# A change to a kernel

A Trainium2 kernel in raw Bass. Each change is traced through the code before it is run; then its result is given, and at the end why.

## The inputs

From the reference program:

~~~python
kernel_name = 'mk_decoder_preln_d4_seqx_r8_fec6e7'
~~~

The reference program's inputs, by name, type and shape:

~~~text
x: float32 [8, 256, 128]
ctx_1024: float32 [8, 512, 128]
mask_SxS2_bf1: bool [256, 512]
mask_BxS2_ik0: int32 [8, 512]
L0_attn_w_qkv: float32 [128, 3072]
L0_attn_w_out: float32 [1024, 128]
L0_attn_b_out: float32 [128]
L0_xattn_Wq: float32 [128, 128]
L0_xattn_bq: float32 [128]
L0_xattn_Wk: float32 [128, 128]
L0_xattn_bk: float32 [128]
L0_xattn_Wv: float32 [128, 128]
L0_xattn_bv: float32 [128]
L0_xattn_Wo: float32 [128, 128]
L0_xattn_bo: float32 [128]
L0_ffn_gate_w: float32 [8, 128]
L0_ffn_w13_weight: float32 [8, 512, 128]
L0_ffn_w2_weight: float32 [8, 128, 256]
L1_attn_Wq: float32 [128, 128]
L1_attn_bq: float32 [128]
L1_attn_Wk: float32 [128, 128]
L1_attn_bk: float32 [128]
L1_attn_Wv: float32 [128, 128]
L1_attn_bv: float32 [128]
L1_xattn_Wq: float32 [128, 128]
L1_xattn_bq: float32 [128]
L1_xattn_Wk: float32 [128, 128]
L1_xattn_bk: float32 [128]
L1_xattn_Wv: float32 [128, 128]
L1_xattn_bv: float32 [128]
L1_ffn_W_r: float32 [128, 128]
L1_ffn_W_k: float32 [128, 128]
L1_ffn_W_v: float32 [128, 128]
L1_ffn_mu_r: float32 [128]
L1_ffn_mu_k: float32 [128]
L2_attn_W_qkv: float32 [128, 384]
L2_attn_b_qkv: float32 [384]
L2_attn_W_proj: float32 [128, 128]
L2_attn_b_proj: float32 [128]
L2_xattn_Wq: float32 [128, 128]
L2_xattn_bq: float32 [128]
L2_xattn_Wk: float32 [128, 128]
L2_xattn_bk: float32 [128]
L2_xattn_Wv: float32 [128, 128]
L2_xattn_bv: float32 [128]
L2_xattn_Wo: float32 [128, 128]
L2_xattn_bo: float32 [128]
L2_ffn_clip_x: float32 [1]
L2_ffn_clip_down: float32 [1]
L2_ffn_w_gate: float32 [352, 128]
L2_ffn_w_up: float32 [352, 128]
L2_ffn_w_down: float32 [128, 352]
L3_attn_W_q: float32 [128, 128]
L3_attn_b_q: float32 [128]
L3_attn_W_k: float32 [128, 128]
L3_attn_b_k: float32 [128]
L3_attn_W_v: float32 [128, 128]
L3_attn_b_v: float32 [128]
L3_attn_W_o: float32 [128, 128]
L3_attn_b_o: float32 [128]
L3_xattn_Wq: float32 [128, 128]
L3_xattn_Wk: float32 [128, 128]
L3_xattn_Wv: float32 [128, 128]
L3_xattn_Wo: float32 [128, 128]
L3_xattn_Wg: float32 [128, 128]
L3_xattn_bg: float32 [128]
L3_ffn_qweights: int32 [6, 128, 128]
L3_ffn_scales: float32 [6, 128, 8]
L3_ffn_biases: float32 [6, 128]
L3_ffn_lora_a: float32 [6, 32, 128]
L3_ffn_lora_b: float32 [6, 128, 32]
L3_ffn_ln_gamma: float32 [3, 128]
L3_ffn_ln_beta: float32 [3, 128]
~~~

## The kernel

This version passes the check below. Parts that the changes do not touch are left out, as marked.

~~~python
from contextlib import ExitStack
import numpy as np
import concourse.bass as bass
from concourse import mybir
F32 = mybir.dt.float32
BF16 = mybir.dt.bfloat16
U8 = mybir.dt.uint8
I32 = mybir.dt.int32
ALU = mybir.AluOpType
ACT = mybir.ActivationFunctionType
X = mybir.AxisListType.X
ENG = mybir.EngineType
P = 128
B, S, SC, D = 8, 256, 512, 128
T = B * S
TC = B * SC
NT = 512
H, DH = 16, 8
PAIRS = H // 2
NPROD = 6
PRODUCTS = ((0, 0, 3), (3, 1, 2), (5, 2, 1))
ROW_MASK = NPROD * DH
ROW_MAX = ROW_MASK + 1
ROWS = ROW_MAX + 2
NEG = -1e30
FLOOR = -1e25
# ... lines 27 to 30 left out
GROUPS = H // 4
HALF = PAIRS // 2
# ... lines 33 to 35 left out
NE, NI = 8, 256
# ... lines 37 to 42 left out
        self.sem = ctx.enter_context(nc.semaphore(name))
        self.base = 0
    def at(self, n):
        return n + self.base
    def advance(self, n):
        self.base += n
class Signals(dict):
    def __init__(self, ctx, nc):
        self.ctx, self.nc = ctx, nc
    def __missing__(self, name):
        self[name] = Signal(self.ctx, self.nc, name)
        return self[name]
    def advance(self, **counts):
        for name, n in counts.items():
            self[name].advance(n)
class Core:
    pass
def setup(nc, ctx, io):
    c = Core()
    c.nc, c.io = nc, io
    def sb(name, shape, dt):
        return ctx.enter_context(nc.sbuf_tensor(name, shape, dt))
    c.xT = sb("xT", [P, T], F32)
    c.xn = sb("xn", [P, T], F32)
    c.mean_w = sb("mean_w", [P, P], F32)
    c.ident = sb("ident", [P, P], F32)
    c.ident_b = sb("ident_b", [P, P], BF16)
    c.consts = sb("consts", [P, CONST_W], F32)
    c.mask_b = sb("mask_b", [P, MASK_W], BF16)
    c.q_stack = [sb(f"q_stack{i}", [P, PAIRS, S], BF16) for i in range(2)]
    c.k_stack = [sb(f"k_stack{i}", [P, PAIRS, SC], BF16) for i in range(2)]
    c.v_pad = [sb(f"v_pad{i}", [P, SC // P, H, VW], F32) for i in range(2)]
# ... lines 75 to 81 stand in the diff
    c.sig = Signals(ctx, nc)
    c.q_scratch = nc.dram_tensor("q_scratch", [P, NPROD, T], BF16).ap()
    c.k_scratch = nc.dram_tensor("k_scratch", [P, NPROD, TC], BF16).ap()
    return c
ATT_W = 3 * P + P + 4 + P + P + 1
C_IDENT, C_EPS = 0, P
C_DEN = C_EPS + 1
C_HEAD = C_DEN + 60
C_SUM = C_HEAD + 2 * P
C_MAGIC = C_SUM + 32
C_HSUM = C_MAGIC + 1
CONST_W = C_HSUM + 64
SHIFTS = (0, 2, 1, 8, 4, 32, 16, 128, 64)
NS = len(SHIFTS)
SU = 64
PAD = max(SHIFTS)
MASK_W = 2 * SC + 4 * S + 6 * P + 2 * NS * SU + B * SU
ARENA_W = 26 * 1024
class Carver:
    def __init__(self, c, start=0):
        self.c, self.at = c, start
    def f32(self, *shape):
        n = int(np.prod(shape))
# ... lines 105 to 107 left out
        return fold(v, shape)
# ... lines 109 to 116 left out
def fold(v, shape):
    if len(shape) == 1:
        return v
    names = "abcdef"[:len(shape)]
    return v.rearrange(f"p ({' '.join(names)}) -> p {' '.join(names)}", **{n: k for n, k in zip(names, shape)})
# ... lines 122 to 125 left out
def keep_clock(c, pe, n, bank=7, width=NT):
    for _ in range(n):
        pe.matmul(c.ps[:, bank, 0:width], c.ident_b[:, :], c.mask_b[:, 0:width], start=True, stop=True, skip_group_check=True)
def norm_variance(c, pe, square, out):
    for j in range(4):
        mm = c_matmul(pe, out[:, j:j + 1], square[:, j * P:(j + 1) * P], c.mean_w[:, 0:1])
# ... lines 132 to 134 left out
        mm = c_matmul(pe, out[:, j * P:(j + 1) * P], rstd[:, j:j + 1].to_broadcast([P, P]), c.ident[:, :])
# ... lines 136 to 194 left out
    def advance(self):
        self.c.sig.advance(ln_mean=4, ln_centred=4, ln_square=4, ln_var=4, ln_std=4, ln_rstd=4, ln_spread=4, ln_scaled=4)
# ... lines 197 to 259 left out
    first = FirstLoads(c)
# ... lines 261 to 272 left out
            sp.wait_ge(g["made"].sem, g["made"].at(4))
# ... lines 274 to 298 left out
                pool.memset(c.v_pad[i][:, :, :, :], 0.0).then_inc(g["cleared"].sem, 1)
            for i in range(2):
                pool.memset(c.q_stack[i][:, :, :], 1.0).then_inc(g["made"].sem, 1)
                pool.memset(c.k_stack[i][:, :, :], 1.0).then_inc(g["made"].sem, 1)
            pool.wait_ge(g["cleared"].sem, g["cleared"].at(2))
            for i in range(2):
                pool.memset(c.v_pad[i][:, :, :, DH:DH + 1], 1.0).then_inc(g["made"].sem, 1)
    norm.advance()
    g.advance(x_in0=16, x_in1=16, x_in2=16, x_in3=16, consts_in=16, mean_made=1, cleared=2, made=6)
def make_masks(c, pool):
    g, first = c.sig, FirstLoads(c)
    pool.wait_ge(g["loaded"].sem, g["loaded"].at(96))
    pool.tensor_scalar(c.mask_b[:, :], first.masks, -1.0, -NEG, ALU.add, ALU.mult).then_inc(g["made"].sem, 1)
    pool.tensor_scalar(c.kmask_b[:, :], first.kmask, 0.0, NEG, ALU.is_equal, ALU.mult).then_inc(g["made"].sem, 1)
def linear_attention(c):
    nc, g, ps = c.nc, c.sig, c.ps
# ... lines 315 to 326 left out
    through = cv.f32(NB, P)
    folded = cv.f32(P)
    sm = c.small
# ... lines 330 to 347 left out
    with nc.Block() as block:
        @block.gpsimd
        def _(pool):
            pool.memset(cbd[:, :, :], 0.0).then_inc(g["cleared"].sem, 1)
            make_masks(c, pool)
            def step(it, par, front, back):
                s = it * 2 + par
                for t in range(2 if front else 0):
                    pool.wait_ge(g["q_recip"].sem, g["q_recip"].at(s * 2 + t + 1))
                    pool.tensor_tensor(heads(qtok[par][:, t, :]), heads(qtok[par][:, t, :]),
                                       qrec[t].unsqueeze(2).to_broadcast([P, XH, XDH]), ALU.mult).then_inc(g["q_soft"].sem, 1)
            steps(ENG.Pool, step)
        @block.tensor
        def _(pe):
            pe.wait_ge(g["weights_in"].sem, g["weights_in"].at(16))
            def step(it, par, front, back):
# ... lines 364 to 366 left out
                prv = 1 - par
# ... lines 368 to 428 left out
                        mm.then_inc(g["through"].sem, 1)
# ... lines 430 to 435 left out
                    mm.then_inc(g["fold"].sem, 1)
# ... lines 437 to 440 left out
        def _(act):
            def step(it, par, front, back):
# ... lines 443 to 466 left out
                        act.wait_ge(g["through"].sem, g["through"].at(b * 2 + u + 1))
# ... lines 468 to 474 left out
                        act.wait_ge(g["fold"].sem, g["fold"].at(s))
# ... lines 476 to 478 left out
        def _(dve):
            def step(it, par, front, back):
# ... lines 481 to 483 left out
                prv = 1 - par
# ... lines 485 to 532 left out
            dve.wait_ge(g["cleared"].sem, g["cleared"].at(1))
            steps(ENG.DVE, step)
    g.advance(weights_in=16, cleared=1, loaded=96, made=2)
# ... lines 536 to 541 left out
W_BV, W_BQ, W_BK, W_BO = 3 * P, 4 * P, 4 * P + 1, 4 * P + 2
# ... lines 543 to 546 left out
A_SUMMED = 0
A_V = A_SUMMED + GROUPS * T
A_REST = A_V + (TC // P) * P
# ... lines 550 to 561 left out
STORES = 16 * len(PRODUCTS)
# ... lines 563 to 565 left out
def store_parts(c, eng, which, nk, t0, t1, sem):
    qpart, kpart = split_parts(c, nk)
    part, scratch, step = (qpart, c.q_scratch, 2 * S) if which == "q" else (kpart, c.k_scratch, 2 * nk)
    at = slice(t0 * step, t1 * step)
    for r, a, count in PRODUCTS:
        if which == "q":
            src = part[:, a, at].unsqueeze(1).to_broadcast([P, count, (t1 - t0) * step])
        else:
            src = part[:, 0:count, at]
        eng.dma_start(scratch[:, r:r + count, at], src).then_inc(sem, 16)
class Program:
    def __init__(self, sync, tensor, scalar, vector, gpsimd, advance, parts=0, values=0, norm=None):
        self.sync, self.tensor, self.scalar, self.vector, self.gpsimd = sync, tensor, scalar, vector, gpsimd
        self.advance, self.parts, self.values, self.norm = advance, parts, values, norm
def gate_tiles(c):
    return Carver(c, A_GATE).f32(T // NT, NT)
def project(c, slot, name, nk, from_ctx, key_mask, begun=False, gated=False):
    nc, g, ps = c.nc, c.sig, c.ps
# ... lines 584 to 587 left out
    vt = fold(c.arena[:, A_V:A_REST], (TC // P, P))
# ... lines 589 to 607 left out
    first = 1 + max(units.index(x) for x in [("q", 0)] + [("k", u) for u in range(NKU)])
# ... lines 609 to 620 left out
        sp.wait_ge(g["parts"].sem, g["parts"].at(first))
# ... lines 622 to 624 left out
        for hf in range(2):
            load_stacks(c, sp, 0, hf, 0, 0, nk, 0 if key_mask else None)
    def tensor(pe):
        def free(kind, n):
            m = used.index((kind, n))
            if m >= 5:
                before, k = used[m - 5]
# ... lines 632 to 684 left out
        keep_clock(c, pe, PARTS_WAIT, bank=bank_of(kind, n))
    def scalar(act):
        def second(n):
            x, u = units[n]
            part = qpart if x == "q" else kpart
            act.wait_ge(g["rest"].sem, g["rest"].at(n + 1))
            act.activation(part[:, 1, u * NT:(u + 1) * NT], rest[:, n % 4, :], ACT.Identity).then_inc(g["part1"].sem, 1)
        def unit(x, u):
            n = units.index((x, u))
            part, bias = (qpart, W_BQ) if x == "q" else (kpart, W_BK)
# ... lines 695 to 727 left out
    def vector(dve):
        bv = w[:, W_BV:W_BV + P].unsqueeze(1)
        def subtract(x, u):
            n = units.index((x, u))
            part, bias = (qpart, W_BQ) if x == "q" else (kpart, W_BK)
            if n >= 4:
                dve.wait_ge(g["parts"].sem, g["parts"].at(n - 3))
# ... lines 735 to 737 left out
        def values(u):
# ... lines 739 to 742 left out
                   .then_inc(g["v_kept"].sem, 1)
# ... lines 744 to 747 left out
                mm.then_inc(g["v_kept"].sem, 1)
# ... lines 749 to 773 left out
    def gpsimd(pool):
        for n, (x, u) in enumerate(units):
            part, s = qpart if x == "q" else kpart, slice(u * NT, (u + 1) * NT)
            pool.wait_ge(g["part1"].sem, g["part1"].at(n + 1))
            pool.tensor_tensor(part[:, 2, s], rest[:, n % 4, :], part[:, 1, s], ALU.subtract).then_inc(g["parts"].sem, 1)
    def advance():
        norm.advance()
        n = len(units)
        g.advance(qk_proj=n, v_proj=nv, part0=n, rest=n, part1=n, parts=n, v_kept=nv, stored_first=2 * STORES)
        g[f"loaded{slot}"].advance(16)
        if from_ctx:
            g.advance(**{f"ctx_in{t}": 16 for t in TS})
        if gated:
            g.advance(gate_in=4, gate_out=4)
    return Program(sync, tensor, scalar, vector, gpsimd, advance, len(units), nv, norm)
def load_stacks(c, sp, par, hf, q_at, k_at, nk, key_mask_at=None):
    sem = c.sig[f"stacked{par}{hf}"].sem
    prs = slice(HALF * hf, HALF * hf + HALF)
    for e in range(2):
        for stack, scratch, at, m in ((c.q_stack, c.q_scratch, q_at, S), (c.k_stack, c.k_scratch, k_at, nk)):
            sp.dma_start(stack[par][64 * e:64 * e + ROW_MASK, prs, 0:m],
                         scratch[:, :, bass.ds(at, m)].rearrange("(q e d) r t -> e (d r) q t", e=2, d=DH)[e, :, prs, :]).then_inc(sem, 16)
        if key_mask_at is not None:
            sp.dma_start(c.k_stack[par][64 * e + ROW_MASK:64 * e + ROW_MASK + 1, prs, 0:nk],
                         c.kmask_b[prs, bass.ds(key_mask_at, S)]).then_inc(sem, 16)
class AttendBuffers:
    def __init__(self, c, wide):
        sm = c.small
        self.summed = fold(c.arena[:, A_SUMMED:A_V], (GROUPS, T))
        self.vt = fold(c.arena[:, A_V:A_REST], (TC // P, P))
        cv = Carver(c, A_REST)
        self.probs = [cv.f32(2 * NT if wide else NT) for _ in range(8)]
        self.maxrow = [c.max_rows[:, i * S:i * S + S] for i in range(2)]
        self.junk = [sm[:, at:at + NT // 2].bitcast(BF16) for at in (352, 656)]
        self.mx = [fold(sm[:, 32 * i:32 * i + 32], (2, 2, 2, HALF)) for i in range(2)]
        self.m3 = [fold(sm[:, 64 + 48 * i:64 + 48 * i + 48], (2, 2, HALF, 3)) for i in range(2)]
# ... lines 810 to 815 stand in the diff
    if unrolled:
        for it in range(1, B // 2):
            body(it, 0, True, True, True)
            body(it, 1, True, True, True)
    else:
        with nc.Fori(1, B // 2, 1, engines=[engine]) as it:
            body(it, 0, True, True, True)
            body(it, 1, True, True, True)
    body(B // 2, 0, False, True, True)
def attend_transfers(c, buf, sp, nk, key_mask, made):
    g = c.sig
    def load(b, hf):
        if b > 1:
            sp.wait_ge(g["logits"].sem, g["logits"].at((b - 2) * H + H // 2 * (hf + 1)))
            sp.wait_ge(g["stored_q"].sem, g["stored_q"].at(STORES))
            sp.wait_ge(g[f"stored_k{b // 2}"].sem, g[f"stored_k{b // 2}"].at(STORES))
        load_stacks(c, sp, b % 2, hf, b * S, b * nk, nk, b * S if key_mask else None)
    def place(s, hf):
        sp.wait_ge(g["turned_out"].sem, g["turned_out"].at(s * 2 + hf + 1))
        for e in range(2):
            sp.dma_start(c.q_stack[s % 2][64 * e + ROW_MAX:64 * e + ROWS, HALF * hf:HALF * hf + HALF, :],
                         buf.maxrow[hf][8 * e:8 * e + 8, :]).then_inc(g[f"max_placed{hf}"].sem, 16)
    for hf in range(2):
        load(1, hf)
# ... lines 840 to 842 left out
    sp.wait_ge(g["parts"].sem, g["parts"].at(made.parts))
    if early:
        store_parts(c, sp, "k", nk, 1, 2, g["stored_k1"].sem)
        place(0, 1)
    store_parts(c, sp, "q", nk, 1, B // 2, g["stored_q"].sem)
    if not early:
        store_parts(c, sp, "k", nk, 1, 2, g["stored_k1"].sem)
        place(0, 0)
        place(0, 1)
    for s in range(1, B + 1):
# ... lines 853 to 857 left out
        if 2 <= k < 4:
            store_parts(c, sp, "k", nk, k, k + 1, g[f"stored_k{k}"].sem)
# ... lines 860 to 863 left out
    for hf in range(2):
        sp.wait_ge(g[f"max_placed{hf}"].sem, g[f"max_placed{hf}"].at(32 * B))
def attend_split(c, buf, pool, s, hf, par):
    g = c.sig
    n = buf.nm[par][:, hf, :, :, :].rearrange("p e t r -> p t e r")
    part = buf.parts[par][:, hf, :, :, :, :]
    ones = buf.ones.unsqueeze(1).unsqueeze(1).to_broadcast([P, 2, 2, HALF])
    pool.wait_ge(g["row_max"].sem, g["row_max"].at(s * 2 + hf + 1))
    pool.tensor_tensor(part[:, :, :, 0, :], n, ones, ALU.mult).then_inc(g["max_rounded"].sem, 1)
    pool.wait_ge(g["max_rounded"].sem, g["max_rounded"].at(s * 2 + hf + 1))
    pool.tensor_tensor(part[:, :, :, 1, :], n, part[:, :, :, 0, :], ALU.subtract).then_inc(g["negmax"].sem, 1)
def attend_pool(c, buf, pool, nch, made, causal=False):
    g = c.sig
    pool.memset(buf.ones, 1.0).then_inc(g["cleared"].sem, 1)
    pool.wait_ge(g["cleared"].sem, g["cleared"].at(1))
    pool.wait_ge(g["v_kept"].sem, g["v_kept"].at(made.values))
    def step(it, par, front, back, before):
# ... lines 881 to 883 left out
        for i in range(H):
            if front and i == (4 if causal else 0):
                if before:
                    pool.wait_ge(g["summed"].sem, g["summed"].at((s - 1) * GROUPS))
                pool.tensor_copy(c.v_pad[par][:, 0:nch, :, 0:DH],
                                 buf.vt[:, bass.ds(s * (SC // P), nch), :].rearrange("p c (h d) -> p c h d", h=H))\
                    .then_inc(g["v_padded"].sem, 1)
            if back and causal:
                pool.wait_ge(g["probs"].sem, g["probs"].at((s - 1) * H + i + 1))
                diag = buf.probs[i % 8][:, 0:3 * P].rearrange("p (a n) -> p a n", a=3)[:, 0::2, :]
                pool.affine_select(diag, diag, [[0, 2], [1, P]], ALU.is_ge, 0.0, 0, -1).then_inc(g["masked"].sem, 1)
# ... lines 895 to 900 left out
def turn_max(c, buf, pe, hf, s, par, first, kept):
    g = c.sig
    if kept is not None:
        pe.wait_ge(g["summed_out0"].sem, g["summed_out0"].at(kept))
    pe.wait_ge(g["negmax"].sem, g["negmax"].at(s * 2 + hf + 1))
    if not first:
        pe.wait_ge(g["turned_out"].sem, g["turned_out"].at((s - 1) * 2 + hf + 1))
    for t in range(2):
        mm = pe.transpose(turned_max(c, hf)[:, t * P:(t + 1) * P],
                          buf.parts[par][:, hf, t, :, :, :].rearrange("p e a r -> p (e a r)"), c.ident_b[:, :])
    mm.then_inc(g["turned"].sem, 1)
def keep_max(c, buf, act, s, hf, first):
    g = c.sig
    placed = g[f"max_placed{hf}"]
    act.wait_ge(g["turned"].sem, g["turned"].at(s * 2 + hf + 1))
    if not first:
        act.wait_ge(placed.sem, placed.at(s * 32))
    act.activation(buf.maxrow[hf][0:16, :], turned_max(c, hf), ACT.Identity).then_inc(g["turned_out"].sem, 1)
def attend_halves(c, pe, i, it, s, par, front, back, loads):
    g = c.sig
    hf = i // (H // 2)
    if front:
        stacked = g[f"stacked{par}{hf}"]
        pe.wait_ge(stacked.sem, stacked.at(it * (16 * loads) + 16 * loads))
    if back:
        placed = g[f"max_placed{hf}"]
        pe.wait_ge(placed.sem, placed.at(s * 32))
def sum_waits(c, pe, grp, b, first, front, ready="probs"):
    g = c.sig
    pe.wait_ge(g[ready].sem, g[ready].at(b * H + 4 * grp + 4))
    if grp == 0:
        pe.wait_ge(g["v_padded"].sem, g["v_padded"].at(b + 1))
    if not (first and grp < 2):
        out = g[f"summed_out{grp % 2}"]
# ... lines 935 to 952 stand in the diff
            if not (first and par == 0 and n < 2):
                pe.wait_ge(g["maxed"].sem, g["maxed"].at(s * NSCORE + n - 1))
            e, pr = i % 2, i // 2
            pe.matmul(ps[:, t, :], c.q_stack[par][64 * e:64 * e + ROW_MAX, pr, t * P:(t + 1) * P],
                      c.k_stack[par][64 * e:64 * e + ROW_MAX, pr, :], start=True, stop=True, skip_group_check=True)\
              .then_inc(g["scores"].sem, 1)
        def logit_mask(i, half, rows, first):
            r, m = slice(64 * rows, 64 * rows + 64), M_XT + 2 * S * half
            return pe.matmul(ps[:, 2 + 2 * (i % 2) + half, :], c.ident_b[r, :], c.mask_b[r, m:m + 2 * S],
                             start=first, stop=False, skip_group_check=True)
        def logit_half(i, half, prv):
            e, pr = 1 - i % 2, i // 2
            bank = 2 + 2 * (i % 2) + half
            for ch in (2 * half, 2 * half + 1):
                mm = pe.matmul(ps[:, bank, (ch % 2) * S:(ch % 2 + 1) * S],
# ... lines 968 to 976 stand in the diff
                               buf.probs[i % 8][:, piece * S:(piece + 1) * S], start=(piece == 0),
                               stop=(piece == nch - 1), skip_group_check=True)
            if piece == nch - 1:
                mm.then_inc(g["summed"].sem, 1)
# ... lines 981 to 1026 stand in the diff
        act.activation(c.small[:, 648:649], c.consts[:, C_EPS:C_EPS + 1], ACT.Exp)
        def keep(grp, b):
            act.wait_ge(g["summed"].sem, g["summed"].at(b * GROUPS + grp + 1))
            act.activation(buf.summed[:, grp, bass.ds(b * S, S)], ps[:, 6 + grp % 2, 0:S], ACT.Identity)\
               .then_inc(g[f"summed_out{grp % 2}"].sem, 1)
# ... lines 1032 to 1088 stand in the diff
    buf = AttendBuffers(c, False)
    nch = S // P
    LOADS = 6 if key_mask else 4
    NSCORE = H // 2
    scale = DH ** -0.5
    M = M_CAUSAL
    def sync(sp):
        attend_transfers(c, buf, sp, S, key_mask, made)
    def gpsimd(pool):
        attend_pool(c, buf, pool, nch, made, True)
    def tensor(pe):
        def mask_bank(bank, m):
            out, rhs = ps[:, bank, 0:3 * P], c.mask_b[:, m:m + 3 * P]
            out, rhs = (v.rearrange("p (a n) -> p a n", a=3)[:, 0::2, :] for v in (out, rhs))
            pe.matmul(out, c.ident_b[:, :], rhs, start=True, stop=False, skip_group_check=True)
        def score_mask(pr, s, par, first):
            if not (first and par == 0 and pr < 2):
                pe.wait_ge(g["maxed"].sem, g["maxed"].at(s * NSCORE + pr - 1))
            for e in range(2):
                mask_bank(2 * (pr % 2) + e, M)
        def scores(i, part, par):
            e, pr = i % 2, i // 2
            bank = 2 * (pr % 2) + e
            q = c.q_stack[par][64 * e:64 * e + ROW_MAX, pr, :]
            k = c.k_stack[par][64 * e:64 * e + ROW_MAX, pr, :]
            if part == 0:
                pe.matmul(ps[:, bank, 0:P], q[:, 0:P], k[:, 0:P], start=False, stop=True, skip_group_check=True)
            else:
                mm = pe.matmul(ps[:, bank, P:3 * P], q[:, P:S], k[:, 0:S], start=False, stop=True, skip_group_check=True)
                if e:
                    mm.then_inc(g["scores"].sem, 1)
        def logit_bank(i, b, first):
            if not (first and i < 2):
                pe.wait_ge(g["probs"].sem, g["probs"].at(b * H + i - 1))
            elif gated and i == 0:
                pe.wait_ge(g["gate_out"].sem, g["gate_out"].at(T // NT))
        def logits(i, part, prv):
            e, pr = 1 - i % 2, i // 2
# ... lines 1127 to 1131 left out
            else:
                pe.matmul(ps[:, bank, S:S + P], k[:, P:S], q[:, P:S], start=True, stop=True, skip_group_check=True)\
                  .then_inc(g["logits"].sem, 1)
        def sum_piece(grp, piece, b, par, first, front=True):
            if piece == 0:
                sum_waits(c, pe, grp, b, first, front, "masked")
            for j in range(4):
                i = 4 * grp + j
                out = ps[32 * j:32 * j + 32, 6 + grp % 2, 0:S]
                v = c.v_pad[par][:, piece, head_of(i), :]
                if piece == 0:
                    mm = pe.matmul(out, v, buf.probs[i % 8][:, 0:S], start=True, stop=False, skip_group_check=True)
                else:
                    mm = pe.matmul(out[:, P:S], v, buf.probs[i % 8][:, S:3 * P], start=False, stop=True, skip_group_check=True)
            if piece:
                mm.then_inc(g["summed"].sem, 1)
        def step(it, par, front, back, before):
            first = isinstance(it, int) and it == 0
            s = it * 2 + par
            b, prv = s - 1, 1 - par
# ... lines 1152 to 1177 left out
        pe.wait_ge(g["v_kept"].sem, g["v_kept"].at(made.values))
        attend_steps(nc, ENG.PE, step)
    def scalar(act):
        act.activation(c.small[:, 648:649], c.consts[:, C_EPS:C_EPS + 1], ACT.Exp)
        def keep(grp, b):
            act.wait_ge(g["summed"].sem, g["summed"].at(b * GROUPS + grp + 1))
            act.activation(buf.summed[:, grp, bass.ds(b * S, S)], ps[:, 6 + grp % 2, 0:S], ACT.Identity)\
               .then_inc(g[f"summed_out{grp % 2}"].sem, 1)
        def step(it, par, front, back, before):
# ... lines 1187 to 1195 left out
                    act.wait_ge(g["logits"].sem, g["logits"].at(b * H + i + 1))
                    if not (first and i < 8):
                        act.wait_ge(g["summed"].sem, g["summed"].at(b * GROUPS + (i - 8) // 4 + 1))
                    act.activation(buf.probs[i % 8][:, 0:3 * P], ps[:, 4 + i % 2, 0:3 * P], ACT.Exp, scale=scale)\
                       .then_inc(g["probs"].sem, 1)
# ... lines 1201 to 1207 left out
    def vector(dve):
        def keep(grp, b):
            dve.wait_ge(g["summed"].sem, g["summed"].at(b * GROUPS + grp + 1))
            dve.tensor_copy(buf.summed[:, grp, bass.ds(b * S, S)], ps[:, 6 + grp % 2, 0:S]).then_inc(g[f"summed_out{grp % 2}"].sem, 1)
        def step(it, par, front, back, before):
# ... lines 1213 to 1217 left out
                    dve.wait_ge(g["scores"].sem, g["scores"].at(s * NSCORE + pr + 1))
# ... lines 1219 to 1221 left out
                       .then_inc(g["maxed"].sem, 1)
                if front and pr % HALF == HALF - 1:
                    m, m3 = buf.mx[par][:, hf, :, :, :], buf.m3[par][:, hf, :, :, :]
                    dve.wait_ge(g["maxed"].sem, g["maxed"].at(s * NSCORE + pr + 1))
# ... lines 1226 to 1228 left out
                    dve.tensor_scalar(buf.nm[par][:, hf, :, :, :], m, FLOOR, -1.0, ALU.max, ALU.mult).then_inc(g["row_max"].sem, 1)
# ... lines 1230 to 1236 left out
    def advance():
        g["over_blocks"].advance(4 * B)
        g["masked"].advance(H * B)
        attend_advance(c, NSCORE, LOADS)
# ... lines 1241 to 1243 left out
def shift_attention(c, slot, name):
    nc, g, ps = c.nc, c.sig, c.ps
# ... lines 1246 to 1253 left out
    own = [cv.f32(B, SU) for _ in range(2)]
# ... lines 1255 to 1257 left out
    sm = c.small
    top, total, part = (fold(sm[:, 64 * i:64 * i + 64], (2, SU // 2)) for i in (1, 2, 3))
# ... lines 1260 to 1275 left out
        at = PAD + SU * u - 2 * o
# ... lines 1277 to 1283 left out
    with nc.Block() as block:
# ... lines 1285 to 1289 left out
            pool.memset(kp[:, :, 0:PAD], 0.0).then_inc(g["cleared"].sem, 1)
            pool.memset(vp[:, :, 0:PAD], 0.0).then_inc(g["cleared"].sem, 1)
            pool.memset(pick, 0.0).then_inc(g["cleared"].sem, 1)
            pool.wait_ge(g["cleared"].sem, g["cleared"].at(3))
# ... lines 1294 to 1301 left out
                    pool.wait_ge(g["scores"].sem, g["scores"].at(u))
# ... lines 1303 to 1314 left out
        def _(pe):
# ... lines 1316 to 1327 left out
            def score(u):
# ... lines 1329 to 1334 left out
                masked = u < 2
# ... lines 1336 to 1346 left out
                mm.then_inc(g["scores"].sem, 1)
# ... lines 1348 to 1402 left out
        def _(act):
            def keep(t):
                if t == 0:
                    act.wait_ge(g[f"loaded{slot}"].sem, g[f"loaded{slot}"].at(16))
                for n in range(3):
                    m = 3 * t + n
                    act.wait_ge(g["qkv_proj"].sem, g["qkv_proj"].at(m + 1))
                    out = (q, kp, vp)[n][:, 2 * t:2 * t + 2, (PAD if n else 0):]
                    act.activation(out, ps[:, 4 + m % 2, :].rearrange("p (b s) -> p b s", b=2), ACT.Identity,
                                   bias=w[:, BIAS + n:BIAS + n + 1]).then_inc(g["qkv_kept"].sem, 1)
# ... lines 1413 to 1417 left out
                act.activation(e, e, ACT.Exp, scale=scale).then_inc(g["probs"].sem, 1)
# ... lines 1419 to 1423 left out
                    dve.wait_ge(g["scores"].sem, g["scores"].at(u))
# ... lines 1425 to 1432 left out
                dve.wait_ge(g["scores"].sem, g["scores"].at(u + 1))
# ... lines 1434 to 1444 left out
                dve.wait_ge(g["probs"].sem, g["probs"].at(u + 1))
                dve.tensor_reduce(tot, e.rearrange("p o m -> p m o"), X, ALU.add).then_inc(g["summed"].sem, 1)
                dve.wait_ge(g["summed"].sem, g["summed"].at(u + 1))
# ... lines 1448 to 1469 left out
            dve.wait_ge(g["cleared"].sem, g["cleared"].at(3))
# ... lines 1471 to 1497 left out
    g.advance(cleared=3, picks=4, qkv_kept=12, qkv_proj=12, scores=NU, pool_products=pool_products[-1],
              dve_products=dve_products[-1], weighted=weighted[NU], added=added[NU], less_max=NU, normed=NU, own_weighted=NU,
              own_spread=NU, spread=2 * NU, residual=NU, out_proj=NU, probs=NU, max_raw=NU, summed=NU, recip=NU)
    g[f"loaded{slot}"].advance(16)
def combine(c, slot, norm, guard=False, gated=False):
    nc, g, ps = c.nc, c.sig, c.ps
    w = c.att_w[slot]
    summed = fold(c.arena[:, A_SUMMED:A_V], (GROUPS, T))
# ... lines 1506 to 1581 left out
    def advance():
        g.advance(den=1, den_recip=1, num=NTI, num_kept=NTI, den_spread=NTI, quotient=NTI, out_proj=NTI, added=NTI)
        if gated:
            g.advance(num_gated=NTI)
        if guard:
            g.advance(den_fixed=1)
# ... lines 1588 to 1592 left out
        self.turned = cv.f32(2, B, P)
# ... lines 1594 to 1621 left out
def batch_attention(c):
    nc, g, ps = c.nc, c.sig, c.ps
# ... lines 1624 to 1634 left out
    sm = c.small
    top, total, part = (sm[:, 64 * i:64 * i + 64] for i in (1, 2, 3))
# ... lines 1637 to 1641 left out
        at = slice(SU * u, SU * (u + 1))
# ... lines 1643 to 1645 left out
    with nc.Block() as block:
        @block.gpsimd
        def _(pool):
            pool.memset(kp[:, 0, :], 0.0).then_inc(g["cleared"].sem, 1)
# ... lines 1650 to 1746 left out
        def _(act):
            def keep(t):
# ... lines 1749 to 1832 left out
def wide_head_attention(c, slot):
# ... lines 1834 to 1836 left out
    nch = SC // P
# ... lines 1838 to 1842 left out
    pr = [cv.f32(2, SC) for _ in range(2)]
    pT = cv.f32(nch, S)
    sm = c.small
    mx, nb, sums, rec = (fold(sm[:, 4 * i:4 * i + 4], (2, 2)) for i in range(4))
# ... lines 1847 to 1854 left out
    with nc.Block() as block:
# ... lines 1856 to 1875 left out
        def _(pe):
            pe.wait_ge(g[f"loaded{slot}"].sem, g[f"loaded{slot}"].at(16))
            def step(it, par, front, back):
                first = isinstance(it, int) and it == 0 and par == 0
                second = isinstance(it, int) and it == 0 and par == 1
                s, prv = it * 2 + par, 1 - par
# ... lines 1882 to 1926 left out
        def _(act):
            def step(it, par, front, back):
                second = isinstance(it, int) and it == 0 and par == 1
                s, prv = it * 2 + par, 1 - par
# ... lines 1931 to 1952 left out
        def _(dve):
            def step(it, par, front, back):
# ... lines 1955 to 1979 left out
    g.advance(staged=B, q_proj=B, k_proj=B, v_proj=B, q_kept=B, k_kept=B, v_kept=B, normed=2 * B, turned=2 * B,
              turned_out=2 * B, probs=2 * B, scores=2 * B, residual=B, summed=B, max_raw=2 * B, maxed=2 * B, recip=2 * B,
# ... lines 1982 to 1988 left out
LAG = 17
# ... lines 1990 to 2002 left out
def experts(c):
    nc, g, ps = c.nc, c.sig, c.ps
    TT = T // P
# ... lines 2006 to 2014 left out
    lg, e, sc, masked, rank = (cv.f32(TT, NE) for _ in range(5))
# ... lines 2016 to 2036 left out
    def tensor(pe):
        def logits(t):
# ... lines 2039 to 2112 left out
    def vector(dve):
# ... lines 2114 to 2118 left out
        def wide(v, n=NE):
# ... lines 2120 to 2200 left out
    def advance():
        norm.advance()
        g.advance(weights_in=16, experts_in=16, late_in=32, scores=1, shares=1, shares_kept=2, turned=1, maxed=1, probs=1, made=3, compared=2 * 3 + 2 * (NE - 1),
                  route_chain=links[0], share_in=N // 2, share_out=N // 2, gate=N, up=N, silu=N, gated=N, act_made=N, down=N, residual=NTI)
    return Program(sync, tensor, scalar, vector, gpsimd, advance, norm=norm)
def token_shift_ffn(c):
# ... lines 2207 to 2211 left out
    step, xr, xk, r, k, k2 = (cv.f32(4, NT) for _ in range(6))
# ... lines 2213 to 2217 left out
    def before(t):
# ... lines 2219 to 2311 left out
class LoraWeights:
# ... lines 2313 to 2320 left out
    def load(self, sp):
        c, g = self.c, self.c.sig
        sp.dma_start(self.qw.bitcast(I32), c.io["qweights"]).then_inc(g["late_in"].sem, 16)
        sp.dma_start(self.qs, c.io["qscales"]).then_inc(g["late_in"].sem, 16)
        sp.dma_start(self.lab[0:LR, :, :], c.io["lora"]).then_inc(g["lora_in"].sem, 16)
        sp.dma_start(self.turned_up, c.io["lora_up"]).then_inc(g["lora_in"].sem, 16)
        sp.dma_start(self.cols, c.io["lora_cols"]).then_inc(g["lora_in"].sem, 16)
# ... lines 2328 to 2362 left out
    def keep(self, act, n, bank):
        c, g = self.c, self.c.sig
        act.wait_ge(g["lora_turned"].sem, g["lora_turned"].at(n + 1))
        act.activation(self.wT[:, 2 * n:2 * n + 2, :].rearrange("p a n -> p (a n)"), c.ps[:, bank, 0:2 * P], ACT.Identity)
    def advance(self):
        self.c.sig.advance(late_in=32, lora_in=48, dequant=2, centring=1, lora_centred=1, lora_kept=2, lora_turned=3)
def quantised_ffn(c):
# ... lines 2370 to 2382 left out
    sm = c.small
# ... lines 2384 to 2393 left out
    def part(v, i):
# ... lines 2395 to 2602 left out
    def advance():
        norm.advance()
        lora.advance()
        g.advance(quant_chain=made[0], weights_in=32, w_scaled=1, w_rounded=3, made=3, w_quant=3, turned=3, weights_kept=2, w_down_kept=1,
                  clip_sig=1, x_max=3, max_turned=2, scaled=2, rounded=NTI + N, lifted=NTI + N, quantised=NTI + (U - 1) * NTI,
                  gate=N, up=N, silu=N, gated=N, h_max=NTI + 1, h_topped=NTI, down=NTI, residual=NTI)
# ... lines 2609 to 2710 left out
    def advance():
        norm.advance()
# ... lines 2713 to 2736 left out
    def advance():
        made.advance()
        attend.advance()
# ... lines 2740 to 2772 left out
    def advance():
        end.advance()
        follow.advance()
# ... lines 2776 to 2793 left out
def turned(a):
# ... lines 2795 to 2845 left out
def kernel(**a):
# ... lines 2847 to 2908 left out
    io, placed = {}, {}
    for name, v in arrays.items():
        v = placed[f"in_{name}"] = np.ascontiguousarray(v)
        io[name] = nc.dram_tensor(f"in_{name}", v.shape, mybir.dt.from_np(v.dtype), kind="ExternalInput").ap()
    io["out"] = nc.dram_tensor("out", (P, T), F32, kind="ExternalOutput").ap()
# ... lines 2914 to 2916 left out
~~~

## The check

Each version is built for the chip and then run in the instruction-level simulator with its race detector on. The run must end, and the outputs must be finite and agree with the reference within bounds. A version can fail by a data race, a semaphore race, a deadlock, NaN or inf, wrong values, a read of memory that it has not written, or a refusal by the build. The simulator fills memory that was never written with NaN and refuses most reads of bytes that still belong to an earlier tile.

## Change 1, to the kernel above

~~~diff
--- before.py
+++ after.py
@@ -75,7 +75,7 @@
     c.kmask_b = sb("kmask_b", [PAIRS, B * S], BF16)
     c.arena = sb("arena", [P, ARENA_W], F32)
     c.small = sb("small", [P, 1024], F32)
-    c.max_rows = sb("max_rows", [16, 2 * S], BF16)
+    c.max_rows = sb("max_rows", [16, 4 * S], BF16)
     c.att_w = [sb(f"att_w{i}", [P, ATT_W], F32) for i in range(2)]
     c.lora = sb("lora", [P, LORA_W], F32)
     c.ps = ctx.enter_context(nc.psum_tensor("ps", [P, 8, NT], F32))
@@ -810,6 +810,10 @@
         self.nm = [fold(sm[:, 160 + 32 * i:192 + 32 * i], (2, 2, 2, HALF)) for i in range(2)]
         self.parts = [fold(sm[:, 288 + 32 * i:320 + 32 * i].bitcast(BF16), (2, 2, 2, 2, HALF)) for i in range(2)]
         self.ones = sm[:, 640:640 + HALF]
+        if wide:
+            self.maxrow = [c.max_rows[:, i * S:i * S + S] for i in range(GROUPS)]
+            self.mx, self.nm = ([fold(sm[:, at + 32 * i:at + 32 * i + 32], (GROUPS, 2, 2, 2)) for i in range(2)] for at in (0, 160))
+            self.parts = [fold(sm[:, 288 + 32 * i:320 + 32 * i].bitcast(BF16), (GROUPS, 2, 2, 2, 2)) for i in range(2)]
 def attend_steps(nc, engine, body, unrolled=False):
     body(0, 0, True, False, False)
     body(0, 1, True, True, False)
@@ -935,18 +939,101 @@
         pe.wait_ge(out.sem, out.at(b * 2 + grp // 2))
     if grp == 0 or grp == 2 and front:
         pe.wait_ge(g["turned_out"].sem, g["turned_out"].at(b * 2 + 2 + grp // 2))
+LATE = 5
+LAG = 10
+TURN = 6
+def wide_transfers(c, buf, sp, made):
+    g = c.sig
+    def load(b, hf):
+        if b > 1:
+            sp.wait_ge(g["logits"].sem, g["logits"].at((b - 2) * H + H // 2 * (hf + 1)))
+            sp.wait_ge(g["stored_q"].sem, g["stored_q"].at(STORES))
+            sp.wait_ge(g[f"stored_k{b // 2}"].sem, g[f"stored_k{b // 2}"].at(STORES))
+        load_stacks(c, sp, b % 2, hf, b * S, b * SC, SC)
+    def place(s, q):
+        sp.wait_ge(g["turned_out"].sem, g["turned_out"].at(s * GROUPS + q + 1))
+        for e in range(2):
+            sp.dma_start(c.q_stack[s % 2][64 * e + ROW_MAX:64 * e + ROWS, 2 * q:2 * q + 2, :],
+                         buf.maxrow[q][4 * e:4 * e + 4, :]).then_inc(g[f"max_placed{q}"].sem, 16)
+    for hf in range(2):
+        load(1, hf)
+    sp.wait_ge(g["parts"].sem, g["parts"].at(made.parts))
+    store_parts(c, sp, "q", SC, 1, B // 2, g["stored_q"].sem)
+    store_parts(c, sp, "k", SC, 1, 2, g["stored_k1"].sem)
+    for s in range(B + 1):
+        if s:
+            place(s - 1, 3)
+            if s + 1 < 4:
+                store_parts(c, sp, "k", SC, s + 1, s + 2, g[f"stored_k{s + 1}"].sem)
+            if s + 1 < B:
+                load(s + 1, 0)
+        if s < B:
+            place(s, 0)
+            place(s, 1)
+            if 0 < s and s + 1 < B:
+                load(s + 1, 1)
+            place(s, 2)
+    for q in range(GROUPS):
+        sp.wait_ge(g[f"max_placed{q}"].sem, g[f"max_placed{q}"].at(32 * B))
+def wide_split(c, buf, pool, s, q, par):
+    g = c.sig
+    n = buf.nm[par][:, q, :, :, :].rearrange("p e t r -> p t e r")
+    part = buf.parts[par][:, q, :, :, :, :]
+    ones = buf.ones[:, 0:2].unsqueeze(1).unsqueeze(1).to_broadcast([P, 2, 2, 2])
+    pool.wait_ge(g["row_max"].sem, g["row_max"].at(s * GROUPS + q + 1))
+    pool.tensor_tensor(part[:, :, :, 0, :], n, ones, ALU.mult).then_inc(g["max_rounded"].sem, 1)
+    pool.wait_ge(g["max_rounded"].sem, g["max_rounded"].at(s * GROUPS + q + 1))
+    pool.tensor_tensor(part[:, :, :, 1, :], n, part[:, :, :, 0, :], ALU.subtract).then_inc(g["negmax"].sem, 1)
+def wide_pool(c, buf, pool, nch, made):
+    g = c.sig
+    pool.memset(buf.ones, 1.0).then_inc(g["cleared"].sem, 1)
+    pool.wait_ge(g["cleared"].sem, g["cleared"].at(1))
+    pool.wait_ge(g["v_kept"].sem, g["v_kept"].at(made.values))
+    def step(it, par, front, back, before):
+        s = it * 2 + par
+        if back:
+            wide_split(c, buf, pool, s - 1, 3, 1 - par)
+        if front:
+            if before:
+                pool.wait_ge(g["summed"].sem, g["summed"].at((s - 1) * GROUPS))
+            pool.tensor_copy(c.v_pad[par][:, 0:nch, :, 0:DH],
+                             buf.vt[:, bass.ds(s * (SC // P), nch), :].rearrange("p c (h d) -> p c h d", h=H))\
+                .then_inc(g["v_padded"].sem, 1)
+            for q in range(3):
+                wide_split(c, buf, pool, s, q, par)
+    attend_steps(c.nc, ENG.Pool, step)
+def wide_turned(c, q):
+    return c.ps[0:8, 6 + q % 2, S:S + P].bitcast(BF16)
+def wide_turn(c, buf, pe, q, s, par, first, kept):
+    g = c.sig
+    if kept is not None:
+        out = g[f"summed_out{q % 2}"]
+        pe.wait_ge(out.sem, out.at(kept))
+    pe.wait_ge(g["negmax"].sem, g["negmax"].at(s * GROUPS + q + 1))
+    if not (first and q < 2):
+        pe.wait_ge(g["turned_out"].sem, g["turned_out"].at(s * GROUPS + q - 1))
+    for t in range(2):
+        mm = pe.transpose(wide_turned(c, q)[:, t * P:(t + 1) * P],
+                          buf.parts[par][:, q, t, :, :, :].rearrange("p e a r -> p (e a r)"), c.ident_b[:, :])
+    mm.then_inc(g["turned"].sem, 1)
+def wide_keep_max(c, buf, act, s, q, first):
+    g = c.sig
+    placed = g[f"max_placed{q}"]
+    act.wait_ge(g["turned"].sem, g["turned"].at(s * GROUPS + q + 1))
+    if not first:
+        act.wait_ge(placed.sem, placed.at(s * 32))
+    act.activation(buf.maxrow[q][0:8, :], wide_turned(c, q), ACT.Identity).then_inc(g["turned_out"].sem, 1)
 def attend_wide(c, masked, made):
     nc, g, ps = c.nc, c.sig, c.ps
     buf = AttendBuffers(c, True)
     nch = SC // P
     LOADS = 4
     NSCORE = 2 * H
-    LATE = 5
     scale = DH ** -0.5
     def sync(sp):
-        attend_transfers(c, buf, sp, SC, False, made)
+        wide_transfers(c, buf, sp, made)
     def gpsimd(pool):
-        attend_pool(c, buf, pool, nch, made)
+        wide_pool(c, buf, pool, nch, made)
     def tensor(pe):
         def score_unit(i, t, s, par, first):
             n = 2 * i + t
@@ -968,9 +1055,16 @@
                                c.k_stack[prv][64 * e:64 * e + ROWS, pr, ch * P:(ch + 1) * P],
                                c.q_stack[prv][64 * e:64 * e + ROWS, pr, :], start=not masked, stop=True, skip_group_check=True)
             return mm
-        def sum_piece(grp, piece, b, par, first, front=True):
+        def sum_piece(grp, piece, b, par, first, front):
             if piece == 0:
-                sum_waits(c, pe, grp, b, first, front)
+                pe.wait_ge(g["probs"].sem, g["probs"].at(b * H + 4 * grp + 4))
+                if grp == 0:
+                    pe.wait_ge(g["v_padded"].sem, g["v_padded"].at(b + 1))
+                if not (first and grp < 2):
+                    out = g[f"summed_out{grp % 2}"]
+                    pe.wait_ge(out.sem, out.at(b * 2 + grp // 2))
+                if grp < 2 or front:
+                    pe.wait_ge(g["turned_out"].sem, g["turned_out"].at(b * GROUPS + grp + 3))
             for j in range(4):
                 i = 4 * grp + j
                 mm = pe.matmul(ps[32 * j:32 * j + 32, 6 + grp % 2, 0:S], c.v_pad[par][:, piece, head_of(i), :],
@@ -981,46 +1075,52 @@
         def step(it, par, front, back, before):
             first = isinstance(it, int) and it == 0
             s = it * 2 + par
-            b, prv = s - 1, 1 - par
             for i in range(H):
-                if i % (H // 2) == 0:
-                    attend_halves(c, pe, i, it, s, par, front, back, LOADS)
-                if not back:
+                j = (i - LAG) % H
+                own = i >= LAG
+                b, prv, here = (s, par, front) if own else (s - 1, 1 - par, back)
+                start = first and not (own and par)
+                if front and i % (H // 2) == 0:
+                    stacked = g[f"stacked{par}{i // (H // 2)}"]
+                    pe.wait_ge(stacked.sem, stacked.at(it * (16 * LOADS) + 16 * LOADS))
+                if here and j % 4 == 0:
+                    placed = g[f"max_placed{j // 4}"]
+                    pe.wait_ge(placed.sem, placed.at((b + 1) * 32))
+                if front and not here:
                     keep_clock(c, pe, 2)
-                elif first and not masked and i < LATE:
-                    keep_clock(c, pe, 1)
-                if back and i == 3:
-                    turn_max(c, buf, pe, 1, b, prv, first, b * 2 if before else None)
-                if front and i == 11:
-                    turn_max(c, buf, pe, 0, s, par, first and par == 0, b * 2 + 1 if back else None)
-                if back and not (first and i < 2):
-                    pe.wait_ge(g["probs"].sem, g["probs"].at(b * H + i - 1))
+                elif front and start and not masked and j < 4:
+                    keep_clock(c, pe, 1, bank=6)
+                if back and i == TURN - 4:
+                    wide_turn(c, buf, pe, 3, s - 1, 1 - par, False, (s - 1) * 2 if before else None)
+                if front and i in (TURN, TURN + 4, TURN + 8):
+                    q = (i - TURN) // 4
+                    wide_turn(c, buf, pe, q, s, par, first and par == 0, (s - 1) * 2 + 1 + q // 2 if back else None)
+                if here and not (start and j < 2):
+                    pe.wait_ge(g["probs"].sem, g["probs"].at(b * H + j - 1))
                 e = i % 2
-                if back and masked:
+                if here and masked:
                     logit_mask(i, 0, e, True).then_inc(g["half_masked"].sem, 1)
                     logit_mask(i, 1, 1 - e, True)
                 if front:
                     score_unit(i, 0, s, par, first)
-                if back:
-                    mm = logit_half(i, 1, prv)
+                if here:
+                    mm = logit_half(j, 1, prv)
                     if masked:
                         mm.then_inc(g["half_masked"].sem, 1)
-                n = i - LATE
-                if back and n >= 0:
-                    sum_piece(n // 4, n % 4, b, prv, first, front)
-                if before and n < 0:
-                    sum_piece((n + H) // 4, n % 4, s - 2, par, False)
-                if back and masked:
-                    pe.wait_ge(g["half_masked"].sem, g["half_masked"].at((b * H + i) * 2 + 2))
+                n = (i - LAG - LATE) % H
+                if i >= LAG + LATE:
+                    if front:
+                        sum_piece(n // 4, n % 4, s, par, first and par == 0, True)
+                elif back:
+                    sum_piece(n // 4, n % 4, s - 1, 1 - par, first, front)
+                if here and masked:
+                    pe.wait_ge(g["half_masked"].sem, g["half_masked"].at((b * H + j) * 2 + 2))
                     logit_mask(i, 1, e, False)
                     logit_mask(i, 0, 1 - e, False)
                 if front:
                     score_unit(i, 1, s, par, first)
-                if back:
-                    logit_half(i, 0, prv).then_inc(g["logits"].sem, 1)
-            if not front:
-                for n in range(H - LATE, H):
-                    sum_piece(n // 4, n % 4, b, prv, False)
+                if here:
+                    logit_half(j, 0, prv).then_inc(g["logits"].sem, 1)
         pe.wait_ge(g["v_kept"].sem, g["v_kept"].at(made.values))
         attend_steps(nc, ENG.PE, step)
     def scalar(act):
@@ -1032,57 +1132,55 @@
         def step(it, par, front, back, before):
             first = isinstance(it, int) and it == 0
             s = it * 2 + par
-            b = s - 1
             for i in range(H):
-                if back and i == 3:
-                    keep_max(c, buf, act, b, 1, first)
-                if front and i == 11:
-                    keep_max(c, buf, act, s, 0, first and par == 0)
-                if back:
-                    if first and i == LATE:
+                j = (i - LAG) % H
+                own = i >= LAG
+                b, here = (s, front) if own else (s - 1, back)
+                start = first and not (own and par)
+                if back and i == TURN - 4:
+                    wide_keep_max(c, buf, act, s - 1, 3, first)
+                if front and i in (TURN, TURN + 4, TURN + 8):
+                    wide_keep_max(c, buf, act, s, (i - TURN) // 4, first and par == 0)
+                if here:
+                    if start and j == LATE:
                         act.wait_ge(g["stored_q"].sem, g["stored_q"].at(STORES))
-                    act.wait_ge(g["logits"].sem, g["logits"].at(b * H + i + 1))
-                    if not (first and i < 8):
-                        act.wait_ge(g["summed"].sem, g["summed"].at(b * GROUPS + (i - 8) // 4 + 1))
+                    act.wait_ge(g["logits"].sem, g["logits"].at(b * H + j + 1))
+                    if not (start and j < 8):
+                        act.wait_ge(g["summed"].sem, g["summed"].at(b * GROUPS + (j - 8) // 4 + 1))
                     bank = 2 + 2 * (i % 2)
-                    act.activation(buf.probs[i % 8], ps[:, bank:bank + 2, :].rearrange("p a n -> p (a n)"), ACT.Exp,
+                    act.activation(buf.probs[j % 8], ps[:, bank:bank + 2, :].rearrange("p a n -> p (a n)"), ACT.Exp,
                                    scale=scale).then_inc(g["probs"].sem, 1)
-                if before and i in (1, 5):
-                    keep(2 + i // 4, s - 2)
-                if back and i in (9, 13):
-                    keep(i // 4 - 2, b)
-            if not front:
-                keep(GROUPS - 2, b)
-                keep(GROUPS - 1, b)
+                if back and i % 4 == 3:
+                    keep(i // 4, s - 1)
         attend_steps(nc, ENG.Activation, step)
     def vector(dve):
         def step(s):
             par = s % 2
             for n in range(NSCORE):
                 i, t = n // 2, n % 2
-                hf, e, pr = i // 8, i % 2, i // 2 % HALF
-                out = buf.mx[par][:, hf, e, t, pr:pr + 1]
+                q, e, r = i // 4, i % 2, i // 2 % 2
+                out = buf.mx[par][:, q, e, t, r:r + 1]
                 dve.wait_ge(g["scores"].sem, g["scores"].at(s * NSCORE + n + 1))
                 if masked:
                     dve.tensor_tensor_reduce(buf.junk[t], ps[:, t, :], c.mask_b[:, M_X + t * SC:M_X + (t + 1) * SC], 1.0, FLOOR,
                                              op0=ALU.add, op1=ALU.max, accum_out=out).then_inc(g["maxed"].sem, 1)
                 else:
                     dve.tensor_reduce(out, ps[:, t, :], X, ALU.max).then_inc(g["maxed"].sem, 1)
-                if n % H == H - 1:
+                if n % 8 == 7:
                     dve.wait_ge(g["maxed"].sem, g["maxed"].at(s * NSCORE + n + 1))
-                    dve.tensor_scalar(buf.nm[par][:, hf, :, :, :], buf.mx[par][:, hf, :, :, :], FLOOR, -1.0, ALU.max, ALU.mult)\
+                    dve.tensor_scalar(buf.nm[par][:, q, :, :, :], buf.mx[par][:, q, :, :, :], FLOOR, -1.0, ALU.max, ALU.mult)\
                        .then_inc(g["row_max"].sem, 1)
         for s in range(B):
             step(s)
     def advance():
         if masked:
             g["half_masked"].advance(2 * H * B)
-        attend_advance(c, NSCORE, LOADS)
+        attend_advance(c, NSCORE, LOADS, GROUPS)
     return Program(sync, tensor, scalar, vector, gpsimd, advance)
-def attend_advance(c, nscore, loads):
-    c.sig.advance(row_max=2 * B, cleared=1, scores=nscore * B, stored_q=STORES, stored_k1=STORES, stored_k2=STORES, stored_k3=STORES, maxed=nscore * B, negmax=2 * B, turned=2 * B, turned_out=2 * B,
-                  logits=H * B, probs=H * B, summed=GROUPS * B, summed_out0=2 * B, summed_out1=2 * B, v_padded=B, max_rounded=2 * B,
-                  max_placed0=32 * B, max_placed1=32 * B,
+def attend_advance(c, nscore, loads, turns=2):
+    c.sig.advance(row_max=turns * B, cleared=1, scores=nscore * B, stored_q=STORES, stored_k1=STORES, stored_k2=STORES, stored_k3=STORES, maxed=nscore * B, negmax=turns * B, turned=turns * B, turned_out=turns * B,
+                  logits=H * B, probs=H * B, summed=GROUPS * B, summed_out0=2 * B, summed_out1=2 * B, v_padded=B, max_rounded=turns * B,
+                  **{f"max_placed{q}": 32 * B for q in range(turns)},
                   **{f"stacked{i}{j}": 16 * loads * B // 2 for i in range(2) for j in range(2)})
 def attend_short(c, key_mask, made, gated=False):
     nc, g, ps = c.nc, c.sig, c.ps
~~~

### Trace

1. The hunks in order.
- `max_rows` grows from `2 * S` to `4 * S` bf16 columns.
- With `wide`, `AttendBuffers` re-views `maxrow` as four slices, and `mx`, `nm`, `parts` by quarter (GROUPS).
- New module names `LATE = 5`, `LAG = 10`, `TURN = 6`; new `wide_transfers`, `wide_split`, `wide_pool`, `wide_turned`, `wide_turn`, `wide_keep_max`. They touch PSUM banks 6 and 7 columns 256:384, and `max_placed0..3`, `turned`, `turned_out`, `negmax`, `row_max`, `max_rounded`.
- PE `sum_piece` gets inline waits; PE `step` delays logits by `LAG` and sums by `LAG + LATE`.
- ACT `step` follows the same lag, with `keep` at `i % 4 == 3`.
- DVE writes `mx` by quarter, `row_max` every 8 units.
- `attend_advance` takes `turns`.

2. Shapes. `parts` holds 32 fp32 columns, which is 64 bf16, and `(4,2,2,2,2)` is 64. `mx` and `nm` need 4*2*2*2 = 32 columns each, at 0, 32 and 160, 192. `max_rows` holds 1024 columns and four slices of 256 end at 1024. The transpose input `p (e a r)` has 8 columns, and `wide_turned` is 8 partitions by 128 fp32, viewed as 256 bf16; t = 0, 1 fill 0:128 and 128:256. The place DMA takes `maxrow[q][4e:4e+4]`, rows (a, r), into two stack rows by two pairs. These agree.

3. DVE counts. Quarter q covers heads 4q to 4q+3, that is units 8q to 8q+7, and `n % 8 == 7` fires once per quarter. `out` is `[q, e, t, r]`, with r = i // 2 % 2. Per step `row_max` gains 4, so `turns * B` = 32 in all; `negmax`, `turned` and `turned_out` also gain 4. The counts agree with `attend_advance(..., GROUPS)`.

4. New names. `max_placed2` and `max_placed3` are created by `Signals.__missing__`. `LATE` was a local of `attend_wide` and is now global. Is `LAG` free? An unindented line stands between `wide_head_attention` and `experts`: `LAG = 17`. The new `LAG = 10` is placed earlier in the same module. A function reads a global when it runs, so after import the later assignment holds, and `attend_wide` sees 17. No local `LAG` in the printed body shadows it.

5. The loops with 17. `j = (i - 17) % 16` is 15, 0, 1, ..., 14 for i = 0..15. `own = i >= LAG` is never true, and `i >= LAG + LATE` (22) is never true. So `here` is `back` throughout, and step (0, 0) has `here` False for all sixteen trips.

6. Step (0, 0) on PE: front True, back False. At each i, `if front and not here: keep_clock(c, pe, 2)` runs with the default `bank=7, width=NT`, writing all 512 columns of bank 7 on all partitions. With 10 this would stop at i = 10; with 17 it goes on to i = 15.

7. Does that meet the max transposes? At i = TURN = 6, `wide_turn` q = 0 uses bank 6. At i = 10, q = 1 uses `6 + q % 2` = bank 7, columns 256:384, rows 0:8, and increments `turned` to 2. ACT's `wide_keep_max` q = 1 waits `turned` >= 2 and reads those bytes into `maxrow[1]`, then increments `turned_out` to 2.

8. At i = 11 PE runs two `keep_clock` matmuls into bank 7 again. What does PE wait on between the q = 1 transpose and these? Only `maxed` in `score_unit(10, 0)` and `score_unit(10, 1)` (values 19 and 20), which DVE increments. DVE waits on `scores` and `maxed`, with nothing from ACT. The next PE wait on `turned_out` is at i = 14, for value 1. So nothing orders PE's write of bank 7 after ACT's read of it. The Trainium skill's PSUM page says a TensorE write and a ScalarE read on one bank and quadrant must be guarded by a semaphore. Rows 0:8 are in the quadrant written, so this is an unordered pair on the same bytes. A slow DVE may space them in time, but no wait does.

9. Could the old code have had the same pair? `turn_max` waits on `summed_out0` alone, which guards bank 6, though `turned_max` itself is left out. The new quarter 1 in bank 7 is what meets `keep_clock`.

10. Step (0, 1), s = 1, i = 0: j = 15, b = 0, `start` True. `if here and not (start and j < 2)` makes PE wait `probs` >= 0 + 15 - 1 = 14. No logits have been issued. ACT at its i = 0 waits `logits` >= 16 before its first Exp. Only ACT raises `probs` and only PE raises `logits`, so both stop for ever. This is a certain hang, one step later than step 8.

11. Other places. `place` in `wide_transfers` follows the order of `turned_out` 1, 2, 3 and later 4, and ACT reuses `maxrow[q]` after `max_placed{q}` reaches s * 32. The Pool split of q = 3 falls at the next step's start, with `parts[1 - par]`. With 17 these later steps are not reached.

12. The call of `attend_wide` lies in left-out lines; if it is not made in this kernel, neither fault would show. The forecast takes it as run, since 512 context columns per batch suit it. Both faults come from `LAG` being 17. The bank 7 race in step (0, 0) is met before the stall in step (0, 1), so a race detector should report a data race first; a hang is the runner-up.

Verdict before the run: it fails with a data race (chance of passing: 6 in 100).

### Result

The version failed with a data race.

~~~text
PsumBankConflict: PSUM bank conflict (core 0): PE WRITE(ps) and the earlier Activation READ(ps) both use PSUM bank 7, partitions 0-31, and nothing orders them: the earlier instruction is Activation instruction #189 and engine PE is only synchronized with Activation instructions through #186.
Prior Instruction I-3215 : ACT Activation wait:S[turned]>=2 out=[dt.bfloat16@max_rows_set+256:[[1024, 8], [1, 256]]] in=[dt.bfloat16@ps_set+7680:[[8192, 8], [1, 256]], 0, 1, 0] func=ActivationFunctionType.Identity  update:S[turned_out]++1
Current Instruction I-1494 :  PE Matmult out=[dt.float32@ps_set+3584:[[4096, 128], [1, 512]]] in=[dt.bfloat16@mask_b_set:[[4480, 128], [1, 512]], dt.bfloat16@ident_b_set:[[128, 128], [1, 128]]] start_tensor_calc=True stop_tensor_calc=True tile_size=(128, 128) tile_position=(0, 0) 
~~~

## Trying a fix

Step 4 found the rebound `LAG`, and steps 6 to 8 its effect. Activation instruction #189 is the q = 1 read behind `turned` >= 2; the PE write is `keep_clock` over bank 7, ordered only after #186. `attend_wide` needs its own 10, while `LAG = 17` stays for its users.

~~~diff
--- before.py
+++ after.py
@@ -940,7 +940,4 @@
     if grp == 0 or grp == 2 and front:
         pe.wait_ge(g["turned_out"].sem, g["turned_out"].at(b * 2 + 2 + grp // 2))
-LATE = 5
-LAG = 10
-TURN = 6
 def wide_transfers(c, buf, sp, made):
     g = c.sig
@@ -1030,4 +1027,5 @@
     LOADS = 4
     NSCORE = 2 * H
+    LATE, LAG, TURN = 5, 10, 6
     scale = DH ** -0.5
     def sync(sp):
~~~

With a local 10, bank 7 clock matmuls end at i = 9, before the q = 1 transpose. Those in bank 6 begin behind `max_placed0` >= 32, which follows ACT's q = 0 read. Step (0, 1) then waits for logits already issued in step (0, 0). The lagged schedule runs for the first time; its counts and bank turns recount well, but the left-out callers and buffer bounds could still hide a second fault. Chance of passing: 85 in 100.

The patched version passed the check.

The run confirms that with 10 bound inside `attend_wide` both the bank 7 conflict and the predicted stall are absent, in the simulator only, since the patched version was not run on a chip. The patch cures the fault and adds no wait; the lag, quarters and fillers all stay. Localising `LATE` and `TURN` was not tested alone, and no printed line needs it. No other printed place needs mending.

## Why change 1 failed

A function looks up a global when it runs, so the module's last assignment decides, not the one nearest above the function. Before the change `attend_wide` used no `LAG`, and its `LATE` was a local, so `LAG = 17` could not reach it. The max transpose of step (0, 0) was then that of half 0 alone, likely in bank 6, away from the bank 7 filler.

The rule for the pair is in the Trainium skill's PSUM page: TensorE and ScalarE on one bank and quadrant need an order. Where the two meet in time the chip raises a collision and reads mostly go wrong. A chip is exposed too (not run).

The trace in hindsight. The forecast before the first run was right, and by the right cause. Steps 4 to 8 decided it. Step 9 is false in "`turn_max` waits on `summed_out0` alone": that wait is made only when `kept` is given, and it also waits `negmax` and, when not first, `turned_out`; its bank rests on the left-out `turned_max`. Step 11 is too broad in "With 17 these later steps are not reached": Pool's split of q = 3 for s = 0 waits for `row_max` >= 4 and its own `max_rounded`, which need only the scores of step (0, 0), so the stall of PE and ACT would not hold it. Step 10's hang recounts correctly (j = 15, `probs` >= 14 against `logits` >= 16) but no run reached it. The patched version lacks it: at i = 0 of step (0, 1), j = 6 waits `probs` >= 5, after six logits were issued. Step 12's doubt, whether `attend_wide` is called, is settled: it is.

To carry over. When a change puts a constant at module level, whether new like `LAG` or moved out of a function like `LATE`, search the whole module for any other module-level assignment of the same name, earlier or later, and run the loops of every function that reads it with the value that holds at call time.
